# A change to a kernel

A Trainium2 kernel in Tile for eight cores. Each change is traced through the code before it is run; then its result is given, and at the end why.

## The inputs

From the reference program:

~~~python
kernel_name = 'mk_xattn_ffn_d1_seqx_r4_acd5a2'
~~~

The reference program's inputs, by name, type and shape, before any split over the cores:

~~~text
x: bfloat16 [16, 256, 256]
ctx_1024: bfloat16 [16, 256, 256]
L0_xattn_Wq: bfloat16 [256, 256]
L0_xattn_Wk: bfloat16 [256, 256]
L0_xattn_Wv: bfloat16 [256, 256]
L0_xattn_Wo: bfloat16 [256, 256]
L0_ffn_gate_w: bfloat16 [2, 256]
L0_ffn_w1: bfloat16 [2, 256, 1024]
L0_ffn_b1: bfloat16 [2, 1024]
L0_ffn_w2: bfloat16 [2, 1024, 256]
L0_ffn_b2: bfloat16 [2, 256]
L0_ffn_sw1: bfloat16 [256, 1024]
L0_ffn_sb1: bfloat16 [1024]
L0_ffn_sw2: bfloat16 [1024, 256]
L0_ffn_sb2: bfloat16 [256]
~~~

## The kernel

This version passes the check below.

~~~python
from contextlib import ExitStack
from concourse import mybir
from concourse.masks import make_identity
BF = mybir.dt.bfloat16
F32 = mybir.dt.float32
I32 = mybir.dt.int32
ALU = mybir.AluOpType
ACTF = mybir.ActivationFunctionType
AX = mybir.AxisListType
ET = mybir.EngineType
H = 16
SAFE = 80.0**2 / 16.0
def input_shard_spec():
    c = ("core_a", "core_b", "hbm")
    return {"x": (c, None, None), "ctx_1024": (c, None, None)}
def kernel(tc, ins, outs):
    nc = tc.nc
    x, ctx, out = ins["x"], ins["ctx_1024"], outs[0]
    Wq, Wk, Wv, Wo = (ins["L0_xattn_W" + c] for c in "qkvo")
    V = nc.vector
    S = nc.scalar
    P = nc.gpsimd
    T = nc.tensor
    with (
        tc.sbuf_pool(name="const", bufs=1) as cp,
        tc.sbuf_pool(name="work", bufs=2) as wp,
        tc.sbuf_pool(name="pt", bufs=10) as ptp,
        tc.psum_pool(name="ps", bufs=2) as ps,
        tc.psum_pool(name="pv", bufs=2) as pvp,
        ExitStack() as phase,
    ):
        pools = {}
        xs = cp.tile([128, 2, 2, 256], BF, name="xs")
        cs = cp.tile([128, 2, 2, 256], BF, name="cs")
        wn = [cp.tile([128, 2, 256], BF, name=f"wn{i}") for i in range(4)]
        def ld(eng, dst, src):
            eng.dma_start(out=dst, in_=src)
        def wld(eng, i, w):
            ld(eng, wn[i][:], w.rearrange("(k p) d -> p k d", p=128))
        def xld(b):
            ld(nc.sync, xs[:, b], x[b].rearrange("(p s) d -> p s d", s=2))
        def cld(b):
            ld(nc.sync, cs[:, b], ctx[b].rearrange("(k p) d -> p k d", k=2))
        wld(nc.sync, 1, Wq)
        wld(nc.scalar, 0, Wk)
        xld(0)
        cld(0)
        xld(1)
        wld(nc.sync, 2, Wv)
        cld(1)
        wld(nc.sync, 3, Wo)
        rows = cp.tile([28, 128], BF, name="rows")
        b2 = cp.tile([3, 256], BF, name="b2")
        ld(nc.sync, rows[0:16, :], ins["L0_ffn_b1"].rearrange("e (j p) -> (e j) p", p=128))
        ld(nc.sync, rows[16:24, :], ins["L0_ffn_sb1"].rearrange("(j p) -> j p", p=128))
        ld(nc.sync, rows[24:28, :], ins["L0_ffn_gate_w"].rearrange("e (k p) -> (e k) p", p=128))
        ld(nc.sync, b2[0:2, :], ins["L0_ffn_b2"][:, :])
        ld(nc.sync, b2[2:3, :], ins["L0_ffn_sb2"].rearrange("(o d) -> o d", o=1))
        w1 = [cp.tile([128, 2, 1024], BF, name=f"w1_{e}") for e in range(3)]
        w2 = [cp.tile([128, 8, 256], BF, name=f"w2_{e}") for e in range(3)]
        for e in (2, 1, 0):
            src = ins["L0_ffn_sw1"] if e == 2 else ins["L0_ffn_w1"][e]
            ld(nc.sync, w1[e][:], src.rearrange("(k p) h -> p k h", p=128))
        for e in (2, 1, 0):
            src = ins["L0_ffn_sw2"] if e == 2 else ins["L0_ffn_w2"][e]
            ld(nc.sync, w2[e][:], src.rearrange("(j p) d -> p j d", p=128))
        ident = cp.tile([128, 128], BF, name="ident")
        warm = cp.tile([128, 256], BF, name="warm")
        mhalf = cp.tile([128, 2], F32, name="mhalf")
        mult = cp.tile([128, 1], F32, name="mult")
        ones = cp.tile([3, 128], BF, name="ones")
        vbd = [cp.tile([128, 2, H, 34], BF, name=f"vbd{b}") for b in range(2)]
        meo = cp.tile([128, 2], F32, name="meo")
        hind = cp.tile([128, 8], BF, name="hind")
        dia3 = cp.tile([128, 128], BF, name="dia3")
        hindw = cp.tile([128, 2, 8], BF, name="hindw")
        ones128 = cp.tile([128, 1], BF, name="ones128")
        wT = [cp.tile([128, 2, 256], BF, name=f"wT{i}") for i in range(4)]
        x1 = [cp.tile([128, 2, 256], F32, name=f"x1_{b}") for b in range(2)]
        x1b = [cp.tile([128, 2, 256], F32, name=f"x1b_{b}") for b in range(2)]
        ys = [[cp.tile([128, 256], BF, name=f"ys{b}{s}") for s in range(2)] for b in range(2)]
        every = [[cp.tile([128, 8, 256], BF, name=f"every{b}{s}") for s in range(2)] for b in range(2)]
        qT = [[cp.tile([128, 2, 256], BF, name=f"qT{b}{e}") for e in range(2)] for b in range(2)]
        kT = [[cp.tile([128, 2, 256], BF, name=f"kT{b}{e}") for e in range(2)] for b in range(2)]
        cT = [cp.tile([128, 2, 256], BF, name=f"cT{b}") for b in range(2)]
        xT = [cp.tile([128, 2, 256], BF, name=f"xT{b}") for b in range(2)]
        hT = [cp.tile([128, 24, 256], BF, name=f"hT{b}") for b in range(2)]
        ac = [cp.tile([128, 2, 4, 256], BF, name=f"ac{b}") for b in range(2)]
        bias = cp.tile([128, 28], F32, name="bias")
        behind = cp.tile([1, 8], BF, name="behind")
        gd = cp.tile([128, 2], F32, name="gd")
        gw = cp.tile([128, 2, 128], BF, name="gw")
        b2bc = cp.tile([128, 256], F32, name="b2bc")
        def mm(dt=F32):
            return ps.tile([128, 512 if dt == F32 else 1024], dt, tag="mm", name="mm")
        def pvt(dt=F32):
            return pvp.tile([128, 512 if dt == F32 else 1024], dt, tag="pv", name="pv")
        def sct(dt=F32):
            return pools["at"].tile([128, 2, 512 if dt == F32 else 1024], dt, tag="sc", name="sc")
        def acopy(out, in_):
            S.activation(out=out, in_=in_, func=ACTF.Copy)
        def vcopy(out, in_):
            V.tensor_copy(out=out, in_=in_)
        def two(t):
            return t.rearrange("p (k f) -> p k f", k=2)
        def weight_T(i, copy, pt):
            pt = two(pt[:, 0:512])
            for ik in range(2):
                for ok in range(2):
                    T.transpose(pt[:, ik, ok * 128 : ok * 128 + 128], wn[i][:, ok, ik * 128 : ik * 128 + 128], ident[:])
            copy(out=wT[i][:], in_=pt)
        def token_T(src, o, copy, pt):
            pt = two(pt[:, 0:512])
            for s in range(2):
                for k in range(2):
                    T.transpose(pt[:, k, s * 128 : s * 128 + 128], src[:, s, k * 128 : k * 128 + 128], ident[:])
            copy(out=o[:], in_=pt)
        def ln_sums(src):
            st = wp.tile([128, 2, 6], F32, name="st")
            for s in range(2):
                V.bn_stats(out=st[:, s], in_=src[:, s])
            return st
        def ln_rstd(st):
            mv = wp.tile([128, 2, 2], F32, name="mv")
            rs = wp.tile([128, 2], F32, name="rs")
            for s in range(2):
                V.bn_aggr(out=mv[:, s], in_=st[:, s])
            V.tensor_scalar(out=rs[:], in0=mv[:, :, 1], scalar1=1e-5, scalar2=None, op0=ALU.add)
            P.tensor_tensor(out=rs[:], in0=rs[:], in1=mhalf[:], op=ALU.pow)
            return mv, rs
        def ln_stats(src):
            return ln_rstd(ln_sums(src))
        def ln_apply(src, mv, rs):
            xn = wp.tile([128, 2, 256], BF, name="xn")
            for s in range(2):
                V.tensor_scalar(
                    out=xn[:, s], in0=src[:, s], scalar1=mv[:, s, 0:1], scalar2=rs[:, s : s + 1],
                    op0=ALU.subtract, op1=ALU.mult,
                )
            return xn
        def proj_T(p, w, src, ot):
            for k in range(2):
                T.matmul(p, lhsT=wT[w][:, k, ot * 128 : ot * 128 + 128], rhs=src[:, k], start=k == 0, stop=k == 1)
        def k_odd(b, p, ot):
            S.activation(out=kT[b][1][:, ot], in_=p, func=ACTF.Copy, scale=meo[:, 1:2])
        def k_even(b, p, ot):
            S.activation(out=kT[b][0][:, ot], in_=p, func=ACTF.Copy, scale=meo[:, 0:1])
        def key_bounds(b, squares, pn):
            for ot in range(2):
                for s in range(2):
                    for i, sq in enumerate(squares[ot]):
                        T.matmul(
                            pn[:, ot, s], lhsT=sq[:, s * 128 : s * 128 + 128], rhs=hindw[:, ot],
                            start=i == 0, stop=i == len(squares[ot]) - 1,
                        )
            bad = cp.tile([128, 32], BF, name=f"bad{b}")
            V.tensor_scalar(
                out=bad[:], in0=pn.rearrange("p o s h -> p (o s h)"), scalar1=SAFE, scalar2=None, op0=ALU.is_gt
            )
            return bad
        def count_unsafe(b, bad, pf):
            T.matmul(pf[0:1, 0:32], lhsT=ones128[:], rhs=bad[:], start=True, stop=True)
            count = cp.tile([1, 1], I32, name=f"count{b}")
            with nc.allow_low_precision("whole numbers up to 128"):
                V.tensor_reduce(out=count[:], in_=pf[0:1, 0:32], axis=AX.X, op=ALU.max)
            return count
        def load_count(count):
            return nc.values_load(
                count[0:1, 0:1], engines=[ET.PE, ET.DVE], min_val=0, max_val=128,
                skip_runtime_bounds_check_because="a count of 128 tokens",
            )
        def values_mm(b, p):
            for s in range(2):
                for k in range(2):
                    T.matmul(p[:, s], lhsT=cT[b][:, k, s * 128 : s * 128 + 128], rhs=wT[2][:, k], start=k == 0, stop=k == 1)
        def values(b, p, copy):
            vs = wp.tile([128, 2, 256], BF, name="vs")
            copy(vs[:], p)
            return vs
        def place_values(b, vs):
            for c in range(2):
                pr_ = slice(64 * c, 64 * c + 64)
                P.tensor_copy(
                    out=vbd[b][pr_, :, :, 17 * c : 17 * c + 16], in_=vs[pr_].rearrange("p s (h d) -> p s h d", d=16)
                )
        def unit(n):
            return n // 4, n // 2 % 2, n % 2
        def qk(n, qs, ks):
            ot, e, w = unit(n)
            sc = sct()
            for kt in range(2):
                for i in range(2):
                    r = slice(32 * (2 * w + i), 32 * (2 * w + i) + 32)
                    T.matmul(
                        sc[:, i, kt * 256 : kt * 256 + 256],
                        lhsT=ks[e][r, ot, kt * 128 : kt * 128 + 128], rhs=qs[e][r, ot], start=True, stop=True,
                    )
            return sc
        def ex(sc, p, scale):
            S.activation(out=p[:].rearrange("p i k q -> p i (k q)"), in_=sc[:], func=ACTF.Exp, scale=scale)
        def ptile():
            return ptp.tile([128, 2, 2, 256], BF, name="p")
        def pv(b, units, pts, between):
            os, rrs = [], []
            for n in units:
                ot, e, w = unit(n)
                o = pvt()
                os.append(o)
                for i in range(2):
                    for s in range(2):
                        for kt in range(2):
                            f = 34 * (4 * i + 2 * s + kt)
                            T.matmul(
                                o[:, f : f + 34], lhsT=pts[n][:, i, kt, s * 128 : s * 128 + 128],
                                rhs=vbd[b][:, kt, 8 * ot + 4 * w + 2 * i + e], start=True, stop=True,
                            )
            between()
            for o in os:
                rr = wp.tile([128, 16], F32, name="rr")
                rrs.append(rr)
                V.reciprocal(out=rr[:], in_=o[:, 0:272].rearrange("p (n f) -> p n f", f=17)[:, :, 16])
            for n, o, rr in zip(units, os, rrs):
                ot, e, w = unit(n)
                V.tensor_tensor(
                    out=ac[b][:, :, :, 128 * ot + 64 * w : 128 * ot + 64 * w + 64].rearrange(
                        "p s c (i e d) -> p e i (s c) d", i=2, e=2
                    )[:, e],
                    in0=o[:, 0:272].rearrange("p (i m f) -> p i m f", i=2, f=17)[:, :, :, 0:16],
                    in1=rr[:].rearrange("p (i m o) -> p i m o", i=2, o=1).to_broadcast([128, 2, 8, 16]),
                    op=ALU.mult,
                )
        def shift_by_max(b):
            ind = cp.tile([128, 256], BF, name=f"ind{b}")
            mng = cp.tile([128, 2, 128], BF, name=f"mng{b}")
            rowc = cp.tile([128, 4], F32, name=f"rowc{b}")
            idc = ident[:].rearrange("p (g u d) -> p g u d", g=4, u=2)
            iv = ind[:].rearrange("p (c q) -> p c q", c=4)
            for e in range(2):
                V.memset(ind[:], 0.0)
                for c in range(4):
                    V.tensor_reduce(out=rowc[:, c : c + 1], in_=idc[:, :, 1 - e, c], axis=AX.X, op=ALU.add)
                    V.tensor_scalar(out=iv[:, c], in0=iv[:, c], scalar1=rowc[:, c : c + 1], scalar2=None, op0=ALU.add)
                V.tensor_scalar(out=qT[b][e][:], in0=qT[b][e][:], scalar1=meo[:, e : e + 1], scalar2=None, op0=ALU.mult)
                for s in range(2):
                    for ot in range(2):
                        V.memset(mng[:, ot], 0.0)
                        for g in range(4):
                            r = slice(32 * g, 32 * g + 32)
                            pm = mm()
                            T.matmul(
                                pm[:, 0:256], lhsT=qT[b][e][r, ot, s * 128 : s * 128 + 128], rhs=kT[b][e][r, ot],
                                start=True, stop=True,
                            )
                            c0 = 32 * g + 16 * (1 - e)
                            V.tensor_reduce(
                                out=mng[:, ot, c0 : c0 + 4],
                                in_=pm[:, 0:256].rearrange("p (c q) -> p c q", c=4),
                                axis=AX.X, op=ALU.max, negate=True,
                            )
                    for ot in range(2):
                        pmt = mm(BF)
                        T.transpose(pmt[:, 0:128], mng[:, ot], ident[:])
                        qs = qT[b][e][:, ot, s * 128 : s * 128 + 128]
                        V.tensor_tensor(out=qs, in0=qs, in1=pmt[:, 0:128], op=ALU.add)
                for ot in range(2):
                    V.tensor_tensor(out=kT[b][e][:, ot], in0=kT[b][e][:, ot], in1=ind[:], op=ALU.add)
        def out_proj(b, aT, po):
            for s in range(2):
                for k in range(2):
                    T.matmul(po[:, s], lhsT=aT[:, k, s * 128 : s * 128 + 128], rhs=wT[3][:, k], start=k == 0, stop=False)
                T.matmul(po[:, s], lhsT=ident[:], rhs=xs[:, b, s], start=False, stop=True)
        def gate_split(xT):
            pg = mm()
            for k in range(2):
                T.matmul(pg[:, 0:256], lhsT=gw[:, k], rhs=xT[:, k], start=k == 0, stop=k == 1)
            xe = wp.tile([128, 2, 2, 256], BF, name="xe")
            for k in range(2):
                V.scalar_tensor_tensor(out=xe[:, 1, k], in0=pg[:, 0:256], scalar=0.0, in1=xT[:, k], op0=ALU.is_gt, op1=ALU.mult)
            P.tensor_tensor(out=xe[:, 0], in0=xT[:], in1=xe[:, 1], op=ALU.subtract)
            return [xe[:, 0], xe[:, 1], xT]
        JS = list(range(16, 24)) + list(range(8, 16)) + list(range(0, 8))
        def hidden(b, j, xx, ph, on_act):
            e = j // 8
            for k in range(2):
                T.matmul(ph, lhsT=w1[e][:, k, (j % 8) * 128 : (j % 8) * 128 + 128], rhs=xx[:, k], start=k == 0, stop=k == 1)
            if on_act:
                S.activation(out=hT[b][:, j], in_=ph, func=ACTF.Relu, bias=bias[:, j : j + 1])
            else:
                V.tensor_scalar(out=hT[b][:, j], in0=ph, scalar1=bias[:, j : j + 1], scalar2=0.0, op0=ALU.add, op1=ALU.max)
        def ff(part):
            if part == 2:
                return pvt()[:, 0:256]
            return pools["ff"].tile([128, 512], F32, tag=f"ff{part}", name=f"ff{part}", bufs=2)[:, 0:256]
        def hidden_n(b, n, xx, ph=None):
            j = JS[n]
            if ph is None:
                ph = ff((0, 2, 1)[n % 3] if b or n > 15 else (1, 1, 0, 0)[n % 4])
            hidden(b, j, xx[j // 8], ph, n % 2 == 0 if b else n > 0 and (n < 14 or n % 3 != 2))
        def ffn_out(b, s):
            py = ff(1)
            for n, j in enumerate(JS):
                T.matmul(py, lhsT=hT[b][:, j, s * 128 : s * 128 + 128], rhs=w2[j // 8][:, j % 8], start=n == 0, stop=n == 23)
            V.tensor_tensor(out=ys[b][s][:], in0=py, in1=x1b[b][:, s], op=ALU.add)
        def after(b):
            st = {}
            def a0():
                st["aT"] = wp.tile([128, 2, 256], BF, name="aT")
                half(0, vcopy if b == 0 else acopy)
            def half(ot, copy=vcopy):
                pa = mm()[:, 0:256]
                for s in range(2):
                    for c in range(4):
                        T.matmul(
                            pa[:, s * 128 : s * 128 + 128], lhsT=ac[b][:, s, c, ot * 128 : ot * 128 + 128],
                            rhs=(dia3 if c == 3 else ident)[:], start=c == 0, stop=c == 3,
                        )
                copy(out=st["aT"][:, ot], in_=pa)
            def a1():
                half(1)
            def a2():
                st["po"] = two(mm()[:])
                out_proj(b, st["aT"], st["po"])
                st["sums"] = ln_sums(st["po"])
            def a3():
                st["ln"] = ln_rstd(st["sums"])
            def a4():
                st["xn"] = ln_apply(st["po"], *st["ln"])
            def a4b():
                acopy(x1[b][:], st["po"])
            def a4c():
                P.tensor_tensor(
                    out=x1b[b][:], in0=x1[b][:],
                    in1=b2bc[:].rearrange("p (o d) -> p o d", o=1).to_broadcast([128, 2, 256]), op=ALU.add,
                )
            def a5():
                st["x2T"] = wp.tile([128, 2, 256], BF, name="x2T")
                token_T(st["xn"], st["x2T"], vcopy if b == 0 else acopy, mm(BF)[:])
            def a6():
                st["xx"] = gate_split(st["x2T"])
            return st, [a0, a1, a2, a3, a4, a4b, a5, a6, a4c]
        ev = [e[:] for es in every for e in es]
        with (
            tc.collective(replica_groups=[list(range(8))], shared_outs=ev, sems=4) as cc,
            tc.manual_schedule(engines={ET.PE, ET.Activation, ET.DVE, ET.Pool}),
        ):
            pools["at"] = phase.enter_context(tc.psum_pool(name="at", bufs=2))
            V.memset(warm[:], 0.0)
            make_identity(nc, ident[:])
            P.memset(mhalf[:], -0.5)
            wps = sct()
            def pad(n):
                for _ in range(n):
                    T.matmul(wps[:, 0, 0:256], lhsT=warm[:, 0:128], rhs=warm[:], start=True, stop=True)
            pad(11)
            for r in range(4):
                V.memset(mult[32 * r : 32 * r + 32, :], float(r + 1))
            V.memset(ones[:], 1.0)
            V.memset(ones128[:], 1.0)
            V.memset(vbd[0][:], 0.0)
            for b in range(2):
                if b == 1:
                    P.memset(vbd[1][:], 0.0)
                for c in range(2):
                    (V if b == 0 else P).memset(vbd[b][64 * c : 64 * c + 64, :, :, 17 * c + 16 : 17 * c + 17], 1.0)
            P.tensor_scalar(out=dia3[:], in0=ident[:], scalar1=mult[:], scalar2=None, op0=ALU.mult)
            idv = ident[:].rearrange("p (g e d) -> p e g d", g=4, e=2)
            for e in range(2):
                V.tensor_reduce(out=meo[:, e : e + 1], in_=idv[:, e], axis=AX.XY, op=ALU.add)
            with nc.allow_low_precision("sums of zeros and one 1"):
                V.tensor_reduce(out=hind[:], in_=ident[:].rearrange("p (h d) -> p h d", d=16), axis=AX.X, op=ALU.add)
            ln0 = ln_stats(xs[:, 0])
            weight_T(1, acopy, mm(BF)[:])
            weight_T(0, acopy, mm(BF)[:])
            token_T(cs[:, 0], cT[0], vcopy, pvt(BF)[:])
            gr = two(pvt()[:, 0:256])
            for ot in range(2):
                for k in range(2):
                    w = wT[1][:, k, ot * 128 : ot * 128 + 128]
                    T.matmul(gr[:, ot], lhsT=w, rhs=w, start=k == 0, stop=k == 1)
            sums1 = ln_sums(xs[:, 1])
            gab = cp.tile([128, 2, 128], BF, name="gab")
            S.activation(out=gab[:], in_=gr, func=ACTF.Abs)
            pad(1)
            pk = [mm(), mm()]
            k2 = [wp.tile([128, 256], BF, name="k2") for _ in range(2)]
            for ot in range(2):
                proj_T(pk[ot][:, 0:256], 0, cT[0], ot)
                S.activation(out=k2[ot][:], in_=pk[ot][:, 0:256], func=ACTF.Square)
            ph = pvt()[:, 0:16].rearrange("p (o h) -> p o h", o=2)
            for ot in range(2):
                T.matmul(ph[:, ot], lhsT=gab[:, ot], rhs=hind[:], start=True, stop=True)
            xn = ln_apply(xs[:, 0], *ln0)
            k_odd(0, pk[0][:, 0:256], 0)
            k_even(0, pk[0][:, 0:256], 0)
            hb = hind[:].rearrange("p (o h) -> p o h", o=1).to_broadcast([128, 2, 8])
            V.tensor_tensor(out=hindw[:], in0=ph, in1=hb, op=ALU.mult)
            ln1 = ln_rstd(sums1)
            w2p = sct(BF)
            weight_T(2, lambda out, in_: None, w2p[:, 0])
            token_T(cs[:, 1], cT[1], lambda out, in_: None, w2p[:, 1])
            acopy(wT[2][:], two(w2p[:, 0, 0:512]))
            x0p = pvt(BF)[:]
            token_T(xn, xT[0], lambda out, in_: None, x0p)
            bad0 = key_bounds(0, [[k2[0][:]], [k2[1][:]]], pvt()[:, 0:32].rearrange("p (o s h) -> p o s h", o=2, s=2))
            V.tensor_copy(out=xT[0][:], in_=two(x0p[:, 0:512]))
            pad(2)
            count0 = count_unsafe(0, bad0, pvt())
            V.tensor_scalar(out=kT[0][0][:, 1], in0=pk[1][:, 0:256], scalar1=meo[:, 0:1], scalar2=None, op0=ALU.mult)
            pad(1)
            vcopy(cT[1][:], two(w2p[:, 1, 0:512]))
            pq = pvt()[:, 0:256]
            proj_T(pq, 1, xT[0], 0)
            acopy(qT[0][0][:, 0], pq)
            pq = pvt()[:, 0:256]
            proj_T(pq, 1, xT[0], 1)
            acopy(qT[0][0][:, 1], pq)
            k_odd(0, pk[1][:, 0:256], 1)
            for ot in range(2):
                P.tensor_copy(out=qT[0][1][:, ot], in_=qT[0][0][:, ot])
            v0p = two(sct()[:, 0])
            values_mm(0, v0p)
            unsafe = load_count(count0)
            with tc.If(unsafe > 0):
                shift_by_max(0)
            pend = {}
            st = {}
            def start_unit(b, n):
                pend[b, n] = ptile()
                ex(qk(n, qT[b], kT[b]), pend[b, n], 0.25)
            def R(b, *units, between=lambda: None):
                return lambda: pv(b, units, {n: pend[b, n] for n in units}, between)
            place_values(0, values(0, v0p, vcopy))
            xn1 = ln_apply(xs[:, 1], *ln1)
            def f_k1():
                pk = two(mm()[:])
                for ot in range(2):
                    proj_T(pk[:, ot], 0, cT[1], ot)
                st["k1"] = wp.tile([128, 2, 256], BF, name="k1")
                vcopy(st["k1"][:], pk)
            def f_k1e():
                k1 = st["k1"]
                st["sq"] = wp.tile([128, 2, 256], BF, name="k21")
                P.tensor_tensor(out=st["sq"][:], in0=k1[:], in1=k1[:], op=ALU.mult)
                for e in range(2):
                    P.tensor_tensor(
                        out=kT[1][e][:], in0=k1[:],
                        in1=meo[:, e : e + 1].rearrange("p (k o) -> p k o", o=1).to_broadcast([128, 2, 256]), op=ALU.mult,
                    )
            def f_x1():
                token_T(xn1, xT[1], vcopy, mm(BF)[:])
            def f_q1():
                pq = two(mm()[:])
                for ot in range(2):
                    proj_T(pq[:, ot], 1, xT[1], ot)
                st["pq"] = pq
            def f_q1e():
                V.tensor_copy(out=qT[1][0][:], in_=st["pq"])
                P.tensor_copy(out=qT[1][1][:], in_=qT[1][0][:])
            def f_v1():
                p = two(mm()[:])
                values_mm(1, p)
                place_values(1, values(1, p, acopy))
            def f_const():
                m = pvt()
                T.matmul(m[:, 0:28], lhsT=rows[:], rhs=ident[0:28, 0:28], start=True, stop=True)
                V.tensor_copy(out=bias[:], in_=m[:, 0:28])
                V.tensor_tensor(out=gd[:], in0=bias[:, 26:28], in1=bias[:, 24:26], op=ALU.subtract)
                P.tensor_copy(out=gw[:], in_=gd[:].rearrange("p (k o) -> p k o", o=1).to_broadcast([128, 2, 128]))
            def f_b2():
                m = mm()[:, 0:256]
                T.matmul(m, lhsT=ones[:], rhs=b2[:], start=True, stop=True)
                acopy(b2bc[:], m)
            def f_norm():
                pn = mm()[:, 0:32].rearrange("p (o s h) -> p o s h", o=2, s=2)
                st["bad1"] = key_bounds(1, [[st["sq"][:, ot]] for ot in range(2)], pn)
            def f_wo():
                weight_T(3, vcopy, mm(BF)[:])
            def f_flag():
                st["count1"] = count_unsafe(1, st["bad1"], mm())
            def f_if():
                with tc.If(load_count(st["count1"]) > 0):
                    shift_by_max(1)
            s0, steps0 = after(0)
            s1, steps1 = after(1)
            def f_pad(n):
                p = mm()
                for _ in range(n):
                    T.matmul(p[:, 0:256], lhsT=warm[:, 0:128], rhs=warm[:], start=True, stop=True)
            def fill(n):
                return lambda: f_pad(n)
            def U(n):
                return lambda: start_unit(n // 8, n % 8)
            half0, half1, wo0, rstd0, ln0_, x1c0, x2t0, gate0, x1b0 = steps0
            def Hn(*units):
                def run():
                    for n in units:
                        hidden_n(0, n, s0["xx"] if n > 7 else [None, None, s0["x2T"]])
                return run
            def to_ff():
                phase.close()
                pools["ff"] = phase.enter_context(tc.psum_pool(name="ff", bufs=2, reuse_waits="tile"))
                ff(0), ff(1)
            order = (
                U(0), f_k1, U(1), f_x1, f_const, f_k1e, U(2), R(0, 0), f_wo, U(3), f_q1, f_q1e,
                U(4), R(0, 1), fill(2), f_norm, U(5), R(0, 2), f_flag, U(6), R(0, 3), fill(3), U(7), R(0, 4, between=f_if), f_v1,
                R(0, 5), U(8), R(0, 6), fill(2), R(0, 7), U(9), half0, fill(1), half1, U(10),
                wo0, U(11), R(1, 0, between=rstd0), U(12), fill(3), U(13), fill(3), ln0_, U(14), fill(1), x2t0,
                R(1, 1), x1c0, U(15), to_ff, R(1, 2), Hn(0, 1), gate0, Hn(2, 3), R(1, 3),
                Hn(4, 5), R(1, 4), Hn(6, 7), R(1, 5), Hn(8, 9), R(1, 6), steps1[0], Hn(10, 11), R(1, 7), f_b2, x1b0, Hn(12, 13),
            )
            for f in order:
                f()
            def send(b, s):
                cc.remote_dma_broadcast_einops(every[b][s][:], ys[b][s][:], remote_sem=cc.sems[2 * b + s], repeat="R p f -> S p R f")
            n = 14
            for f, k in zip(steps1[1:5], (1, 3, 3, 2)):
                for _ in range(k):
                    hidden_n(0, n, s0["xx"])
                    n += 1
                f()
            for n in range(n, 24):
                hidden_n(0, n, s0["xx"])
            ffn_out(0, 0)
            send(0, 0)
            steps1[5]()
            steps1[8]()
            steps1[6]()
            ffn_out(0, 1)
            send(0, 1)
            steps1[7]()
            for n in range(24):
                hidden_n(1, n, s1["xx"])
            for s in range(2):
                ffn_out(1, s)
                send(1, s)
            for b in range(2):
                for s in range(2):
                    cc.wait_inc(cc.sems[2 * b + s], 16, acquire=[every[b][s][:]])
        ov = out.rearrange("(r b) (p s) d -> b s p r d", b=2, s=2)
        for b in range(2):
            for s in range(2):
                eng = nc.scalar if (b, s) == (1, 0) else nc.sync
                if (b, s) == (1, 0):
                    eng.dma_start(out=behind[:], in_=ys[1][1][0:1, 0:8])
                eng.dma_start(out=ov[b, s], in_=every[b][s][:])
~~~

## The check

Each version is built for the chip and then run in the instruction-level simulator with its race detector on. The run must end, and the outputs must be finite and agree with the reference within bounds. A version can fail by a data race, a semaphore race, a deadlock, NaN or inf, wrong values, a read of memory that it has not written, or a refusal by the build. The simulator fills memory that was never written with NaN and refuses most reads of bytes that still belong to an earlier tile. Tile gives a tile its slot at its first write; tiles of one tag take their slots in the order in which the code first writes them, while other ready work may be reordered; a deadlock over slots is found when the kernel is built.

## Change 1, to the kernel above

~~~diff
--- before.py
+++ after.py
@@ -118,7 +118,7 @@
         def ln_sums(src):
             st = wp.tile([128, 2, 6], F32, name="st")
             for s in range(2):
-                V.bn_stats(out=st[:, s], in_=src[:, s])
+                V.bn_stats(out=st[:, s], in_=src[s])
             return st
         def ln_rstd(st):
             mv = wp.tile([128, 2, 2], F32, name="mv")
@@ -134,7 +134,7 @@
             xn = wp.tile([128, 2, 256], BF, name="xn")
             for s in range(2):
                 V.tensor_scalar(
-                    out=xn[:, s], in0=src[:, s], scalar1=mv[:, s, 0:1], scalar2=rs[:, s : s + 1],
+                    out=xn[:, s], in0=src[s], scalar1=mv[:, s, 0:1], scalar2=rs[:, s : s + 1],
                     op0=ALU.subtract, op1=ALU.mult,
                 )
             return xn
@@ -267,8 +267,8 @@
         def out_proj(b, aT, po):
             for s in range(2):
                 for k in range(2):
-                    T.matmul(po[:, s], lhsT=aT[:, k, s * 128 : s * 128 + 128], rhs=wT[3][:, k], start=k == 0, stop=False)
-                T.matmul(po[:, s], lhsT=ident[:], rhs=xs[:, b, s], start=False, stop=True)
+                    T.matmul(po[s], lhsT=aT[:, k, s * 128 : s * 128 + 128], rhs=wT[3][:, k], start=k == 0, stop=False)
+                T.matmul(po[s], lhsT=ident[:], rhs=xs[:, b, s], start=False, stop=True)
         def gate_split(xT):
             pg = mm()
             for k in range(2):
@@ -318,7 +318,12 @@
             def a1():
                 half(1)
             def a2():
-                st["po"] = two(mm()[:])
+                if b == 0:
+                    st["po"] = [mm()[:, 0:256], mm()[:, 0:256]]
+                else:
+                    p = two(mm()[:])
+                    st["po"] = [p[:, 0], p[:, 1]]
+                    st["both"] = p
                 out_proj(b, st["aT"], st["po"])
                 st["sums"] = ln_sums(st["po"])
             def a3():
@@ -326,7 +331,11 @@
             def a4():
                 st["xn"] = ln_apply(st["po"], *st["ln"])
             def a4b():
-                acopy(x1[b][:], st["po"])
+                if b == 0:
+                    for s in range(2):
+                        acopy(x1[b][:, s], st["po"][s])
+                else:
+                    acopy(x1[b][:], st["both"])
             def a4c():
                 P.tensor_tensor(
                     out=x1b[b][:], in0=x1[b][:],
@@ -334,7 +343,7 @@
                 )
             def a5():
                 st["x2T"] = wp.tile([128, 2, 256], BF, name="x2T")
-                token_T(st["xn"], st["x2T"], vcopy if b == 0 else acopy, mm(BF)[:])
+                token_T(st["xn"], st["x2T"], vcopy if b == 0 else acopy, (pvt if b == 0 else mm)(BF)[:])
             def a6():
                 st["xx"] = gate_split(st["x2T"])
             return st, [a0, a1, a2, a3, a4, a4b, a5, a6, a4c]
@@ -368,7 +377,7 @@
                 V.tensor_reduce(out=meo[:, e : e + 1], in_=idv[:, e], axis=AX.XY, op=ALU.add)
             with nc.allow_low_precision("sums of zeros and one 1"):
                 V.tensor_reduce(out=hind[:], in_=ident[:].rearrange("p (h d) -> p h d", d=16), axis=AX.X, op=ALU.add)
-            ln0 = ln_stats(xs[:, 0])
+            ln0 = ln_stats([xs[:, 0, 0], xs[:, 0, 1]])
             weight_T(1, acopy, mm(BF)[:])
             weight_T(0, acopy, mm(BF)[:])
             token_T(cs[:, 0], cT[0], vcopy, pvt(BF)[:])
@@ -377,7 +386,7 @@
                 for k in range(2):
                     w = wT[1][:, k, ot * 128 : ot * 128 + 128]
                     T.matmul(gr[:, ot], lhsT=w, rhs=w, start=k == 0, stop=k == 1)
-            sums1 = ln_sums(xs[:, 1])
+            sums1 = ln_sums([xs[:, 1, 0], xs[:, 1, 1]])
             gab = cp.tile([128, 2, 128], BF, name="gab")
             S.activation(out=gab[:], in_=gr, func=ACTF.Abs)
             pad(1)
@@ -389,7 +398,7 @@
             ph = pvt()[:, 0:16].rearrange("p (o h) -> p o h", o=2)
             for ot in range(2):
                 T.matmul(ph[:, ot], lhsT=gab[:, ot], rhs=hind[:], start=True, stop=True)
-            xn = ln_apply(xs[:, 0], *ln0)
+            xn = ln_apply([xs[:, 0, 0], xs[:, 0, 1]], *ln0)
             k_odd(0, pk[0][:, 0:256], 0)
             k_even(0, pk[0][:, 0:256], 0)
             hb = hind[:].rearrange("p (o h) -> p o h", o=1).to_broadcast([128, 2, 8])
@@ -430,7 +439,7 @@
             def R(b, *units, between=lambda: None):
                 return lambda: pv(b, units, {n: pend[b, n] for n in units}, between)
             place_values(0, values(0, v0p, vcopy))
-            xn1 = ln_apply(xs[:, 1], *ln1)
+            xn1 = ln_apply([xs[:, 1, 0], xs[:, 1, 1]], *ln1)
             def f_k1():
                 pk = two(mm()[:])
                 for ot in range(2):
@@ -482,12 +491,12 @@
                     shift_by_max(1)
             s0, steps0 = after(0)
             s1, steps1 = after(1)
-            def f_pad(n):
-                p = mm()
+            def f_pad(n, p):
+                p = p()
                 for _ in range(n):
                     T.matmul(p[:, 0:256], lhsT=warm[:, 0:128], rhs=warm[:], start=True, stop=True)
-            def fill(n):
-                return lambda: f_pad(n)
+            def fill(n, p=mm):
+                return lambda: f_pad(n, p)
             def U(n):
                 return lambda: start_unit(n // 8, n % 8)
             half0, half1, wo0, rstd0, ln0_, x1c0, x2t0, gate0, x1b0 = steps0
@@ -502,9 +511,9 @@
                 ff(0), ff(1)
             order = (
                 U(0), f_k1, U(1), f_x1, f_const, f_k1e, U(2), R(0, 0), f_wo, U(3), f_q1, f_q1e,
-                U(4), R(0, 1), fill(2), f_norm, U(5), R(0, 2), f_flag, U(6), R(0, 3), fill(3), U(7), R(0, 4, between=f_if), f_v1,
-                R(0, 5), U(8), R(0, 6), fill(2), R(0, 7), U(9), half0, fill(1), half1, U(10),
-                wo0, U(11), R(1, 0, between=rstd0), U(12), fill(3), U(13), fill(3), ln0_, U(14), fill(1), x2t0,
+                U(4), R(0, 1), fill(2), f_norm, U(5), R(0, 2), f_flag, U(6), R(0, 3), fill(3), U(7), R(0, 4, between=f_if), R(0, 5),
+                R(0, 6), U(8), R(0, 7), half0, f_v1, fill(1), half1, U(9),
+                wo0, U(10), U(11), R(1, 0, between=rstd0), U(12), fill(3, pvt), U(13), fill(3, pvt), ln0_, U(14), fill(1, pvt), x2t0,
                 R(1, 1), x1c0, U(15), to_ff, R(1, 2), Hn(0, 1), gate0, Hn(2, 3), R(1, 3),
                 Hn(4, 5), R(1, 4), Hn(6, 7), R(1, 5), Hn(8, 9), R(1, 6), steps1[0], Hn(10, 11), R(1, 7), f_b2, x1b0, Hn(12, 13),
             )
~~~

### Trace

1. The hunks in diff order.
- `ln_sums`, `ln_apply`: `src[:, s]` becomes `src[s]`, so the source is a list of two [128, 256] operands.
- `out_proj`: `po[:, s]` becomes `po[s]`.
- `a2`: for b = 0, two "mm" tiles instead of one; for b = 1, one tile with list views plus `st["both"]`.
- `a4b`: two ACT copies for b = 0, one from `both` for b = 1.
- `a5`: for b = 0 the transpose target moves from tag "mm" to tag "pv".
- `ln0`, `sums1`, `xn`, `xn1`: callers pass lists.
- `f_pad`, `fill`: gain an allocator argument.
- `order`: `f_v1` moves behind `half0`; `half0` moves ahead of `U(9)`; two fills vanish; three fills go to `pvt`.

2. Do all callers of the changed helpers pass lists? `ln_stats` is called once, with `[xs[:, 0, 0], xs[:, 0, 1]]`. `ln_sums` is called from `ln_stats`, for `sums1` and in `a2`. `ln_apply` is called for `xn`, `xn1` and in `a4`. Every one now supplies a list. `xs` is [128, 2, 2, 256], so `xs[:, 0, 1]` is [128, 256], the bytes that `xs[:, 0][:, 1]` named. `out_proj` has one caller, `a2`. No stale tensor argument remains.

3. Shapes in `a2`/`a4b`. For b = 0, `mm()[:, 0:256]` is 1 KiB of a 2 KiB bank. Each takes three matmuls: k = 0 with start, k = 1, then the identity with stop. The two groups now lie in different banks, so one group's start cannot touch the other's bits. For b = 1, group s = 0 finishes before s = 1 starts in the same bank; the Trainium skill's PSUM page says the start clears bits, not data, so the finished half stays. `x1[b][:, s]` is [128, 256] fp32, matching `po[s]`; ScalarE may read PSUM. The b = 1 path sets `both` in `a2`, before `a4b` reads it.

4. Can the second "mm" tile of `wo0` deadlock the tag, which has two slots? The mm sequence near there is: `half0` pa, `f_v1` p, `fill(1)`, `half1` pa, po[0], po[1]. With two slots alternating: `f_v1` takes the other slot; `fill(1)` takes half0's after its `vcopy`; `half1` takes f_v1's after its `acopy`; po[0] takes fill's, which has only PE accesses; po[1] takes half1's after the `vcopy` of `aT`. That vcopy is written before `wo0` and must precede `out_proj` anyway. All waits point to instructions already issued.

5. Does any "mm" allocation fall between `wo0` and the last read of po[0] and po[1], `x1c0`? The list is U(10), U(11), R(1, 0, between=rstd0), U(12), fill(3, pvt), U(13), fill(3, pvt), ln0_, U(14), fill(1, pvt), x2t0, R(1, 1), x1c0. The U units use tag "sc" in pool "at". R uses `pvt`. `rstd0` works on SBUF only. The fills carry `pvt` explicitly, and x2t0 has b = 0, so it uses `pvt(BF)`. No mm request occurs. After x1c0 the first is `pg = mm()` in `gate0`; by then DVE's `ln0_` and ACT's `x1c0` have both been written. The question closes with that order line.

6. The "pv" tag, two slots, with the new users. R(1, 0): o, freed by DVE's reciprocal and multiply. Then fill, fill, fill, x2t0, R(1, 1). The fills are written by PE and read by nobody. The second fill takes a slot behind earlier PE work; the x2t0 tile takes a fill's slot and is freed by `vcopy`, written at once. R(1, 1) takes the other slot; R(1, 2) takes x2t0's slot after the vcopy. DVE's order is x2t0 vcopy, then R(1, 1), so no reversed wait exists. The BF tile is 1024 × 2 = 2048 bytes, one bank. Its transposes write 128 contiguous columns at even offsets, so pairs are aligned words.

7. Is `f_v1` still early enough? It writes `vbd[1]` through `values` (ACT) and `place_values` (Pool). The first reader of `vbd[1]` is R(1, 0), which comes after half1, U(9), wo0, U(10), U(11). The inputs `cT[1]` and `wT[2]` were written before the first If. The "vs" tag has two slots and this is its second tile. Closed by `half0, f_v1, fill(1), half1`.

8. The moved attention units. R(0, 5), R(0, 6) follow U(7), so their `pend` entries exist when the lambdas run. U(8) is the first user of `qT[1]`, `kT[1]` and comes after R(0, 4, between=f_if), so it reads shifted values if the branch ran. `half0` reads `ac[0]` columns 0:128, units 0–3, and `half1` columns 128:256, units 4–7; R(0, 7) precedes both. The order retains each of U(0)–U(15) once, and R(0, 0)–R(0, 7), R(1, 0)–R(1, 7) once each.

9. The "p" tag with ten slots. U(10) is the eleventh tile and needs unit 0's slot, released by R(0, 0). U(15) is the sixteenth and needs the slot of unit 5, read by R(0, 5), long since issued. For "sc" with two slots: U(9) needs U(7)'s slot, freed by its exp; U(11) needs U(9)'s, whose exp is written before U(10). ACT meets U(8) exp, f_v1 copy, U(9) exp in the same order as PE produces them. No cycle.

10. Consecutive R(0, 4), R(0, 5), R(0, 6) on "pv": the third o takes R(0, 4)'s slot, whose multiply is written after `f_if` and before R(0, 5). DVE runs it before R(0, 5)'s reciprocal. Inside the If, `shift_by_max` takes mm tiles; the outstanding ones are the fill and the count tile, whose reduce in `f_flag` is already written. Closed.

11. Same-bank access by two engines: DVE's `ln_apply` and ACT's `acopy` both read po tiles. Tile orders same-bank pairs within a tensor, and the collision rule on the PSUM page is met by that. The fills' `warm` operand and 256 output columns fit a pv tile. Bank total is 2 + 2 + 4 = 8, unchanged, since pools keep their `bufs`.

12. `f_pad(n, p)` rebinds `p = p()`; `fill(n, p=mm)` passes the function, not a tile, so allocation happens when the item runs. The call `(pvt if b == 0 else mm)(BF)` resolves similarly. The wp tags st, mv, rs, xn keep their sequence. At `to_ff`, the last "sc" tile U(15) precedes the close, and Hn(0, 1) needs only `x2T`, written in x2t0.

13. Weighing: no fault was found. The riskiest new access is po holding both "mm" slots from `wo0` to `x1c0`; it closes because every item between uses `pvt` or "sc", with `gate0` the next mm user after `x1c0`. The arithmetic is unchanged. The forecast is a pass.

Verdict before the run: it passes the check (chance of passing: 94 in 100).

### Result

The version passed the check.

## Why change 1 passed

A near version deadlocked:

~~~text
concourse.bass_interp.DeadlockException: Deadlock detected!
Tile mm_972 (needed by I-973, InstMatmult from kernel.py::497) is waiting for a slot of tag 'mm' (without tag= or offset=, a tile's tag is its name) of pool 'ps' (bufs=2); all of that tag's slots are held by mm_922, mm_923.
If the tiles on a line above must be live at the same time, raise bufs= for their tag or give some of them another tag.
Core 0, ins I-974, InstMatmult from kernel.py::497 deadlocked waiting for instruction I-973, InstMatmult from kernel.py::497 to start in instruction I-974
[cut]
~~~

From that version to this one:

~~~diff
--- before.py
+++ after.py
@@ -492,10 +492,10 @@
             s0, steps0 = after(0)
             s1, steps1 = after(1)
-            def f_pad(n):
-                p = mm()
+            def f_pad(n, p):
+                p = p()
                 for _ in range(n):
                     T.matmul(p[:, 0:256], lhsT=warm[:, 0:128], rhs=warm[:], start=True, stop=True)
-            def fill(n):
-                return lambda: f_pad(n)
+            def fill(n, p=mm):
+                return lambda: f_pad(n, p)
             def U(n):
                 return lambda: start_unit(n // 8, n % 8)
@@ -514,5 +514,5 @@
                 U(4), R(0, 1), fill(2), f_norm, U(5), R(0, 2), f_flag, U(6), R(0, 3), fill(3), U(7), R(0, 4, between=f_if), R(0, 5),
                 R(0, 6), U(8), R(0, 7), half0, f_v1, fill(1), half1, U(9),
-                wo0, U(10), U(11), R(1, 0, between=rstd0), U(12), fill(3), U(13), fill(3), ln0_, U(14), fill(1), x2t0,
+                wo0, U(10), U(11), R(1, 0, between=rstd0), U(12), fill(3, pvt), U(13), fill(3, pvt), ln0_, U(14), fill(1, pvt), x2t0,
                 R(1, 1), x1c0, U(15), to_ff, R(1, 2), Hn(0, 1), gate0, Hn(2, 3), R(1, 3),
                 Hn(4, 5), R(1, 4), Hn(6, 7), R(1, 5), Hn(8, 9), R(1, 6), steps1[0], Hn(10, 11), R(1, 7), f_b2, x1b0, Hn(12, 13),
~~~

Change 1 makes `wo0` take two "mm" tiles for batch 0: `st["po"] = [mm()[:, 0:256], mm()[:, 0:256]]`. The tag has two slots, so both stay taken until `ln0_` and `x1c0` have read them. The items between `wo0` and `U(14)` must therefore ask for no "mm" tile, since `x1c0` stands behind U(14)'s exp on ACT. `fill(3, pvt), U(13), fill(3, pvt), ln0_, U(14), fill(1, pvt), x2t0` keeps that, since each fill takes a "pv" slot; U uses "sc" and `x2t0` uses `pvt`. The next `mm()` is in `gate0`, written after `x1c0`.

In the near version the fills called `mm()`. Its message says that mm_972 waits while mm_922 and mm_923 hold all slots, and that it is needed by a matmul at kernel.py::497, which is the `T.matmul` of `f_pad`. The message does not name the items, but its numbers fit only one reading. The holders have consecutive numbers, as the two po tiles asked for in one list would. From there the code through U(12) makes 48 further tiles and instructions, 924 to 971, so mm_972 is the tile of the first `fill(3)` after U(12). PE would stop at that fill. U(13)'s scores stand behind it on PE, U(13)'s exp needs them, and `x1c0` stands behind that exp on ACT under `tc.manual_schedule`, so the slots are never freed. In the kernel before the change po was one tile, which left a slot free for the fills. The rule, waiting on a tag whose slots are all held, comes from the message.

On a chip. No chip run of this version is shown, and a pass in the simulator leaves that open.

The trace in hindsight. The forecast was right. Step 5 decided it, listing every item between `wo0` and `x1c0` and finding no "mm" request.

Step 1, "two fills vanish": the order had seven fill items and has six, so one vanishes, `fill(2)` after R(0, 6).

Step 8, "the first user of `qT[1]`, `kT[1]`": `f_q1e` already reads `qT[1][0]`, and `shift_by_max(1)` uses both if its branch runs. U(8) is the first to read them for scores after that branch, which is what the step needs.

Step 12, "needs only `x2T`": `hidden` also reads `w1[2]` and `bias`, both written earlier.

Step 13, "every item between uses `pvt` or "sc"": `rstd0` and `ln0_` ask for no PSUM tile at all, which is equally safe.

Step 6 left open which "pv" slot the second fill gets; R(1, 0)'s is freed by DVE's multiply, written before it. The pass settles that no slot cycle arises on "pv".

To carry over. When a change under `tc.manual_schedule` makes one item hold every slot of a tag, list each item written between it and the last read of those tiles and check that none, padding matmuls included, asks for that tag ahead of work that the last read waits for.
